# A change to a kernel

A Trainium2 kernel in Tile for eight cores. Each change is traced through the code before it is run; then its result is given, and at the end why.

## The reference

~~~python
import numpy as np
import jax
import jax.numpy as jnp
def _softmax(x, axis=-1):
    return jax.nn.softmax(x, axis=axis)
def _gelu(x):
    return jax.nn.gelu(x, approximate=True)
def _silu(x):
    return jax.nn.silu(x)
def _sigmoid(x):
    return jax.nn.sigmoid(x)
def _layernorm(x, axis=-1, eps=1e-05):
    m = jnp.mean(x, axis=axis, keepdims=True)
    v = jnp.var(x, axis=axis, keepdims=True)
    return (x - m) / jnp.sqrt(v + eps)
def _scatter_add(tgt, idx, src, axis=0):
    return tgt.at[idx].add(src)
def _segment_sum(src, seg, n):
    return jax.ops.segment_sum(src, seg, n)
kernel_name = 'mk_prb_d1_jaxref_r8_66ae17'
def setup_float32(seed: int=0):
    np.random.seed(seed)
    _w = jnp.asarray
    def _L0_attn_setup():
        import jax, jax.numpy as jnp
        import numpy as np
        HIDDEN = 256
        HEADS = 16
        HEAD_DIM = HIDDEN // HEADS
        NEG = -10000000000.0
        key = jax.random.key(0)
        k1, k2, k3 = jax.random.split(key, 3)
        x = jax.random.normal(k1, (2, 256, HIDDEN), dtype=jnp.float32)
        w_qkv = jax.random.normal(k2, (HIDDEN, 3 * HIDDEN), dtype=jnp.float32) / np.sqrt(HIDDEN)
        w_out = jax.random.normal(k3, (HIDDEN, HIDDEN), dtype=jnp.float32) / np.sqrt(HIDDEN)
        return {'x': x, 'w_qkv': w_qkv, 'w_out': w_out}
    _L0_attn_in = _L0_attn_setup()
    def _L0_ffn_setup():
        import jax, jax.numpy as jnp
        import numpy as np
        BF16 = jnp.bfloat16
        E4M3 = jnp.float8_e4m3fn
        FEATURES = 256
        HIDDEN = 1024
        B, S = (4, 256)
        def _qdot(x, w, out_dtype=BF16):
            return jnp.dot(x.astype(E4M3), w.astype(E4M3), preferred_element_type=out_dtype)
        key = jax.random.key(0)
        k1, k2, k3 = jax.random.split(key, 3)
        x = jax.random.normal(k1, (B, S, FEATURES), dtype=BF16)
        w_gating = jax.random.normal(k2, (2, FEATURES, HIDDEN), dtype=jnp.float32) / np.sqrt(FEATURES)
        w_linear = jax.random.normal(k3, (HIDDEN, FEATURES), dtype=jnp.float32) / np.sqrt(HIDDEN)
        return {'x': x, 'w_gating': w_gating, 'w_linear': w_linear}
    _L0_ffn_in = _L0_ffn_setup()
    _d = {'L0_attn_x': _L0_attn_in['x'], 'L0_attn_w_qkv': _L0_attn_in['w_qkv'], 'L0_attn_w_out': _L0_attn_in['w_out'], 'L0_ffn_w_gating': _L0_ffn_in['w_gating'], 'L0_ffn_w_linear': _L0_ffn_in['w_linear']}
    _x0 = _d['L0_attn_x']
    _d['L0_attn_x'] = jax.random.normal(jax.random.fold_in(jax.random.key(0), 1), (16, 256, 256), dtype=_x0.dtype)
    del _x0
    return _d
def reference_float32(L0_attn_x, L0_attn_w_qkv, L0_attn_w_out, L0_ffn_w_gating, L0_ffn_w_linear):
    def _L0_attn_ref(x, w_qkv, w_out):
        import jax, jax.numpy as jnp
        import numpy as np
        HIDDEN = 256
        HEADS = 16
        HEAD_DIM = HIDDEN // HEADS
        NEG = -10000000000.0
        b, s, _ = x.shape
        qkv = x @ w_qkv
        qkv = qkv.reshape(b, s, 3, HEADS, HEAD_DIM)
        q, k, v = (qkv[:, :, 0], qkv[:, :, 1], qkv[:, :, 2])
        scale = jnp.sqrt(jnp.float32(HEAD_DIM)).astype(x.dtype)
        q = q / scale
        scores = jnp.einsum('bqhd,bkhd->bhqk', q, k)
        causal_mask = jnp.arange(s)[:, None] >= jnp.arange(s)[None, :]
        scores = jnp.where(causal_mask[None, None], scores, NEG)
        attn = jax.nn.softmax(scores, axis=-1)
        out = jnp.einsum('bhqk,bkhd->bqhd', attn, v).reshape(b, s, HIDDEN)
        return out @ w_out
    def _L0_ffn_ref(x, w_gating, w_linear):
        import jax, jax.numpy as jnp
        import numpy as np
        BF16 = jnp.bfloat16
        E4M3 = jnp.float8_e4m3fn
        FEATURES = 256
        HIDDEN = 1024
        B, S = (4, 256)
        def _qdot(x, w, out_dtype=BF16):
            return jnp.dot(x.astype(E4M3), w.astype(E4M3), preferred_element_type=out_dtype)
        ff_gate = _qdot(x, w_gating[0])
        gate_value = jax.nn.gelu(ff_gate)
        ff1 = _qdot(x, w_gating[1])
        activations = gate_value * ff1
        outputs = _qdot(activations, w_linear)
        return outputs
    x = L0_attn_x
    xn = _layernorm(x, axis=-1)
    x = x + _L0_attn_ref(xn, L0_attn_w_qkv, L0_attn_w_out) + _L0_ffn_ref(xn, L0_ffn_w_gating, L0_ffn_w_linear)
    return x
_drawn_inputs = setup_float32
def setup_float32(seed=0):
    import zlib
    import numpy as np
    out = dict(_drawn_inputs(seed))
    spreads = {}
    factors = {}
    for name, (base, spread) in spreads.items():
        noise = np.random.default_rng([zlib.crc32(name.encode()), seed]).standard_normal(out[name].shape)
        drawn = base * np.exp(spread * noise) if base else spread * noise
        out[name] = jnp.asarray(drawn.astype(out[name].dtype))
    for name, factor in factors.items():
        out[name] = (out[name] * factor).astype(out[name].dtype)
    return out
def setup_inputs():
    return {k: jnp.asarray(v).astype(jnp.bfloat16) for k, v in setup_float32(0).items()}
def reference(**inputs):
    out = reference_float32(**{k: v.astype(jnp.float32) for k, v in inputs.items()})
    return jax.tree.map(lambda v: v.astype(jnp.bfloat16), out)
~~~

## The kernel

This version passes the check below.

~~~python
import contextlib
import math
from concourse import mybir
from concourse.libnrt import (
    PhysicalAddress,
    get_dma_mask_from_physical,
    logical_to_physical_core_id,
)
from concourse.masks import make_identity
ACT = mybir.ActivationFunctionType
ALU = mybir.AluOpType
ENG = mybir.EngineType
BF = mybir.dt.bfloat16
F16 = mybir.dt.float16
F32 = mybir.dt.float32
I16 = mybir.dt.int16
I32 = mybir.dt.int32
GRID = 1.5 * 2.0**30
DOWN, UP = 2.0**-8, 2.0**8
ALL8 = ("core_a", "core_b", "hbm")
def input_shard_spec():
    return {
        "L0_attn_x": (ALL8, None, None),
        "L0_ffn_w_gating": (None, None, ALL8),
        "L0_ffn_w_linear": (ALL8, None),
    }
def kernel(tc, ins, outs):
    nc = tc.nc
    x, w_qkv, w_out = ins["L0_attn_x"], ins["L0_attn_w_qkv"], ins["L0_attn_w_out"]
    w_gat, w_lin = ins["L0_ffn_w_gating"], ins["L0_ffn_w_linear"]
    out = outs[0]
    groups = [list(range(8))]
    def grid(o, i):
        nc.vector.tensor_scalar(out=o, in0=i, scalar1=GRID, scalar2=GRID, op0=ALU.add, op1=ALU.subtract)
    def scale(eng, o, i, s):
        eng.tensor_scalar(out=o, in0=i, scalar1=s, scalar2=None, op0=ALU.mult)
    with contextlib.ExitStack() as es:
        sb = es.enter_context(tc.sbuf_pool(name="sb", bufs=1))
        wk = es.enter_context(tc.sbuf_pool(name="wk", bufs=2))
        ps = es.enter_context(tc.psum_pool(name="ps", bufs=8))
        xs = [sb.tile([128, 2, 256], BF, name=f"xs{b}") for b in range(2)]
        xr = x.rearrange("b (q p) f -> p b q f", p=128)
        nc.sync.dma_start(out=xs[0][:], in_=xr[:, 0])
        nc.scalar.dma_start(out=xs[1][:], in_=xr[:, 1])
        wsh = sb.tile([128, 6, 128], BF, name="wsh")
        wgr = w_gat.rearrange("g (k p) n -> p g k n", p=128)
        wq = sb.tile([128, 2, 768], BF, name="wq")
        nc.sync.dma_start(out=wq[:], in_=w_qkv.rearrange("(k p) n -> p k n", p=128))
        nc.scalar.dma_start(out=wsh[:, 0:2, :], in_=wgr[:, 1])
        nc.sync.dma_start(out=wsh[:, 2:4, :], in_=wgr[:, 0])
        nc.sync.dma_start(out=wsh[:, 4:6, :], in_=w_lin.rearrange("p (a n) -> p a n", a=2))
        wo = sb.tile([128, 2, 256], BF, name="wo")
        nc.sync.dma_start(out=wo[:], in_=w_out.rearrange("(k p) n -> p k n", p=128))
        es.enter_context(tc.manual_schedule(engines={ENG.PE, ENG.DVE, ENG.Activation, ENG.Pool}))
        nc.scalar.preload_act_table_set("natural_log_exp_and_others")
        epst = sb.tile([128, 1], F32, name="epst")
        nc.vector.memset(epst[:], 1e-5)
        lnd = sb.tile([128, 1], F32, name="lnd")
        nc.vector.memset(lnd[:], math.log(DOWN))
        warm = sb.tile([128, 512], BF, name="warm")
        nc.vector.memset(warm[:], 0.0)
        pidx = sb.tile([128, 1], I32, name="pidx")
        nc.gpsimd.iota(pidx[:], pattern=[[0, 1]], base=0, channel_multiplier=1)
        podd = sb.tile([128, 1], I32, name="podd")
        nc.vector.tensor_scalar(out=podd[:], in0=pidx[:], scalar1=4, scalar2=1,
                                op0=ALU.logical_shift_right, op1=ALU.bitwise_and)
        ident16 = sb.tile([128, 128], F16, name="ident16")
        make_identity(nc, ident16[:])
        mh = [sb.tile([128, 1], F32, name=f"mh{i}") for i in range(2)]
        nc.vector.tensor_copy(out=mh[1][:], in_=podd[:])
        nc.vector.tensor_scalar(out=mh[0][:], in0=mh[1][:], scalar1=-1.0, scalar2=1.0, op0=ALU.mult, op1=ALU.add)
        va = [sb.tile([128, 2, 16, 18], BF, name=f"va{b}") for b in range(2)]
        for b in range(2):
            nc.gpsimd.memset(va[b][:, :, :, 16:18], DOWN)
        ident = sb.tile([128, 128], BF, name="ident")
        nc.gpsimd.tensor_copy(out=ident[:], in_=ident16[:])
        ones = sb.tile([128, 1], BF, name="ones")
        nc.vector.memset(ones[:], 1.0)
        w1 = sb.tile([128, 8, 2, 128], F16, name="w1")
        w2 = sb.tile([128, 8, 4, 128], F16, name="w2")
        land = [sb.tile([128, 8, 256], BF, name=f"land{t}") for t in range(4)]
        res = [sb.tile([128, 256], BF, name=f"res{t}") for t in range(4)]
        cc = es.enter_context(
            tc.collective(replica_groups=groups, shared_outs=[w1[:], w2[:]] + [e[:] for e in land], sems=6)
        )
        def heat(n, w=512):
            pw = ps.tile([128, 512], F32, name="pw", tag="s")
            for _ in range(n):
                nc.tensor.matmul(out=pw[:, 0:w], lhsT=warm[:, 0:128], rhs=warm[:, 0:w], start=True, stop=True)
        xh = [sb.tile([128, 2, 256], F16, name=f"xh{b}") for b in range(2)]
        xnT = [sb.tile([128, 2, 256], F16, name=f"xnT{b}") for b in range(2)]
        xq = [sb.tile([128, 2, 256], F16, name=f"xq{b}") for b in range(2)]
        qT = {(i, b, j): sb.tile([128, 256], BF, name=f"qT{i}{b}{j}") for i in range(2) for b in range(2) for j in range(2)}
        kT = {(b, j): sb.tile([128, 256], BF, name=f"kT{b}{j}") for b in range(2) for j in range(2)}
        mvs = {}
        pts = {}
        def stats(b):
            st = wk.tile([128, 2, 6], F32, name="st")
            mv = wk.tile([128, 2, 2], F32, name="mv")
            rs = wk.tile([128, 2], F32, name="rs")
            for q in range(2):
                nc.vector.bn_stats(out=st[:, q, :], in_=xs[b][:, q, :])
            mvs[b] = (st, mv, rs)
        def moments(b):
            st, mv, rs = mvs[b]
            for q in range(2):
                nc.vector.bn_aggr(out=mv[:, q, :], in_=st[:, q, :])
            nc.scalar.activation(out=rs[:], in_=mv[:, :, 1], func=ACT.Ln, bias=epst[:], scale=1.0)
            nc.scalar.activation(out=rs[:], in_=rs[:], func=ACT.Exp, scale=-0.5, bias=lnd[:])
        def norm(b):
            _, mv, rs = mvs[b]
            for q in range(2):
                nc.vector.tensor_scalar(out=xh[b][:, q, :], in0=xs[b][:, q, :], scalar1=mv[:, q, 0:1],
                                        scalar2=rs[:, q : q + 1], op0=ALU.subtract, op1=ALU.mult)
        def flip(b):
            pts[b] = ps.tile([128, 2, 256], F16, name="pt", tag="s")
            for q in range(2):
                for k in range(2):
                    nc.tensor.transpose(out=pts[b][:, k, q * 128 : (q + 1) * 128],
                                        in_=xh[b][:, q, k * 128 : (k + 1) * 128], identity=ident16[:])
        def qk(b, j, split=False):
            pqk = [ps.tile([128, 2, 256], F32, name="pqk", tag="s") for _ in range(1 + split)]
            pqk = [t[:, i, :] for i, t in zip(range(2), (pqk[0], pqk[-1]))]
            for i, c in enumerate((256, 0)):
                for k in range(2):
                    nc.tensor.matmul(out=pqk[i], lhsT=wq[:, k, c + 128 * j : c + 128 * j + 128],
                                     rhs=xnT[b][:, k, :], start=(k == 0), stop=(k == 1))
            return pqk
        def qmask(eng, i, b, j, pqk):
            if eng is nc.scalar:
                eng.activation(out=qT[i, b, j][:], in_=pqk[1], func=ACT.Copy, scale=mh[i][:])
            else:
                eng.tensor_scalar(out=qT[i, b, j][:], in0=pqk[1], scalar1=mh[i][:], scalar2=None, op0=ALU.mult)
        def kcopy(b, j, pqk):
            nc.vector.tensor_copy(out=kT[b, j][:], in_=pqk[0])
        def vproj(b):
            pv = ps.tile([128, 2, 256], F32, name="pv", tag="s")
            for u in range(2):
                for k in range(2):
                    nc.tensor.matmul(out=pv[:, u, :], lhsT=xnT[b][:, k, u * 128 : (u + 1) * 128],
                                     rhs=wq[:, k, 512:768], start=(k == 0), stop=(k == 1))
            return pv
        def vcopy(b, pv):
            nc.vector.tensor_copy(out=va[b][:, :, :, 0:16], in_=pv[:].rearrange("p u (h d) -> p u h d", h=16))
        ff1 = [sb.tile([128, 8, 256], BF, name=f"ff1{b}") for b in range(2)]
        attn = [sb.tile([128, 2, 16, 16], BF, name=f"attn{b}") for b in range(2)]
        rsum = sb.tile([128, 2, 2, 16], F32, name="rsum")
        Pt = {}
        mask = dict(compare_op=ALU.is_ge, fill=0.0, base=0, channel_multiplier=-1)
        def scores(b, d):
            P = Pt[b, d] = wk.tile([128, 4, 512], BF, name="P", bufs=6)
            s = [ps.tile([128, 512], F32, name="s", tag="s") for _ in range(4)]
            w = 256 if d < 2 else 128
            parts = [(j, h) for j in ((d,) if d < 2 else (0, 1)) for h in range(2)]
            for n, (j, h) in enumerate(parts):
                for r in range(4):
                    rr = slice(32 * r, 32 * r + 32)
                    nc.tensor.matmul(out=s[r][:, n * w : (n + 1) * w], lhsT=kT[b, j][rr, 256 - w : 384 - w],
                                     rhs=qT[h, b, j][rr, 256 - w : 256], start=True, stop=True)
            for r in range(4):
                nc.scalar.activation(out=P[:, r, :], in_=s[r][:], func=ACT.Exp, scale=0.08 * UP * UP)
                if r % 2:
                    m = P[:, r - 1 : r + 1, :].rearrange("p r (n q) -> p (r n) q", q=w)[:, :, 0:128]
                    nc.gpsimd.affine_select(out=m, in_=m, pattern=[[0, 1024 // w], [1, 128]], **mask)
        def weighted(b, j):
            O = ps.tile([128, 2, 8, 17], F32, name="O", tag="s")
            for r in range(4):
                for h in range(2):
                    g = 2 * r + h
                    hd = 8 * j + g
                    nc.tensor.matmul(out=O[:, 0, g, :], lhsT=Pt[b, j][:, r, h * 256 : h * 256 + 128],
                                     rhs=va[b][:, 0, hd, 0:17], start=True, stop=True)
                    nc.tensor.matmul(out=O[:, 1, g, :], lhsT=Pt[b, j][:, r, h * 256 + 128 : h * 256 + 256],
                                     rhs=va[b][:, 0, hd, 0:17], start=True, stop=False)
                    c = (2 * j + h) * 128
                    nc.tensor.matmul(out=O[:, 1, g, :], lhsT=Pt[b, 2][:, r, c : c + 128],
                                     rhs=va[b][:, 1, hd, 0:17], start=False, stop=True)
            rl = rsum[:, b, :, 8 * j : 8 * j + 8]
            nc.vector.reciprocal(out=rl, in_=O[:, :, :, 16])
            nc.vector.tensor_tensor(out=attn[b][:, :, 8 * j : 8 * j + 8, :], in0=O[:, :, :, 0:16],
                                    in1=rl.unsqueeze(3).broadcast_to([128, 2, 8, 16]), op=ALU.mult)
        def up(b, m2):
            pf = ps.tile([128, 2, 256], F32, name="pf", tag="s")
            for i in range(2):
                for k in range(2):
                    nc.tensor.matmul(out=pf[:, i, :], lhsT=w1[:, 2 * m2 + i, k, :], rhs=xq[b][:, k, :],
                                     start=(k == 0), stop=(k == 1))
            scale(nc.vector, ff1[b][:, 2 * m2 : 2 * m2 + 2, :], pf[:], UP)
        act = [[sb.tile([128, 4, 128], F16, name=f"act{t}{h}") for h in range(2)] for t in range(4)]
        gl = {}
        def gate(t, h):
            pf = ps.tile([128, 4, 128], F32, name="pg", tag="s")
            for i in range(4):
                for k in range(2):
                    nc.tensor.matmul(out=pf[:, i, :], lhsT=w2[:, 4 * h + i, k, :],
                                     rhs=xq[t // 2][:, k, (t % 2) * 128 : (t % 2) * 128 + 128],
                                     start=(k == 0), stop=(k == 1))
            g = gl[t, h] = wk.tile([128, 4, 128], BF, name="g", bufs=8)
            nc.scalar.activation(out=g[:], in_=pf[:], func=ACT.Gelu_apprx_tanh, scale=UP * UP)
        def glu(t):
            for h in range(2):
                nc.vector.tensor_tensor(out=act[t][h][:], in0=gl[t, h][:],
                                        in1=ff1[t // 2][:, 4 * h : 4 * h + 4, (t % 2) * 128 : (t % 2) * 128 + 128],
                                        op=ALU.mult)
            for h in range(2):
                grid(act[t][h][:].bitcast(I16), act[t][h][:].bitcast(I16))
        wos = sb.tile([128, 2, 256], BF, name="wos")
        attnT = [sb.tile([128, 2, 256], BF, name=f"attnT{b}") for b in range(2)]
        pt2 = {}
        def turn(b, evac=True):
            pt = pt2[b] = ps.tile([128, 2, 256], BF, name="pt2", tag="s")
            for k in range(2):
                for q in range(2):
                    nc.tensor.transpose(out=pt[:, k, q * 128 : (q + 1) * 128],
                                        in_=attn[b][:, q, 8 * k : 8 * k + 8, :].rearrange("p h d -> p (h d)"),
                                        identity=ident[:])
            if evac:
                turned(b)
        def turned(b):
            nc.vector.tensor_copy(out=attnT[b][:], in_=pt2[b][:])
        py = {}
        def outproj(t):
            py[t] = ps.tile([128, 256], F32, name="py", tag="s")
            for k in range(2):
                nc.tensor.matmul(out=py[t][:], lhsT=attnT[t // 2][:, k, (t % 2) * 128 : (t % 2) * 128 + 128],
                                 rhs=wos[:, k, :], start=(k == 0), stop=False)
        def down(t):
            for m in range(8):
                nc.tensor.matmul(out=py[t][:], lhsT=act[t][m // 4][:, m % 4, :],
                                 rhs=w2[:, m, 2:4, :].rearrange("p a n -> p (a n)"), start=False, stop=(m == 7))
        def finish(t):
            nc.vector.scalar_tensor_tensor(out=res[t][:], in0=py[t][:], scalar=UP * UP, in1=xs[t // 2][:, t % 2, :],
                                           op0=ALU.mult, op1=ALU.add)
        okm = sb.tile([128, 64], BF, name="okm")
        count = sb.tile([1, 1], I32, name="count")
        def check():
            r = rsum[:].rearrange("p b t h -> p (b t h)")
            scale_ok = dict(out=okm[:], in0=r)
            nc.vector.tensor_scalar(scalar1=1e-30, scalar2=None, op0=ALU.is_ge, **scale_ok)
            nc.vector.scalar_tensor_tensor(scalar=1e30, in1=okm[:], op0=ALU.is_le, op1=ALU.mult, **scale_ok)
        def tally():
            pc = ps.tile([1, 64], F32, name="pc", tag="s")
            nc.tensor.matmul(out=pc[:], lhsT=ones[:], rhs=okm[:], start=True, stop=True)
            return pc
        def tallied(pc):
            with nc.allow_low_precision(reason="a count of at most 8192 is exact"):
                nc.vector.tensor_reduce(out=count[:], in_=pc[:], axis=mybir.AxisListType.X, op=ALU.add)
        hm = sb.tile([128, 4], F32, name="hm")
        def guarded(b, j, h):
            q = wk.tile([128, 4, 256], BF, name="gq")
            nc.vector.tensor_tensor(out=q[:], in0=qT[h, b, j][:].unsqueeze(1).broadcast_to([128, 4, 256]),
                                    in1=hm[:].unsqueeze(2).broadcast_to([128, 4, 256]), op=ALU.mult)
            s = [ps.tile([128, n, 512 // n], F32, name="gs", tag="s") for n in (2, 2, 4)]
            for i in range(2):
                nc.tensor.matmul(out=s[i][:], lhsT=kT[b, j][:, 0:128], rhs=q[:, 2 * i : 2 * i + 2, :],
                                 start=True, stop=True)
            nc.tensor.matmul(out=s[2][:], lhsT=kT[b, j][:, 128:256], rhs=q[:, :, 128:256], start=True, stop=True)
            def causal(lo, hi):
                for m in (lo[:, :, 0:128], hi):
                    nc.gpsimd.affine_select(out=m, in_=m, pattern=[[0, 4], [1, 128]], compare_op=ALU.is_ge, fill=-1e30,
                                            base=0, channel_multiplier=-1)
            lo = wk.tile([128, 4, 256], F32, name="glo")
            hi = wk.tile([128, 4, 128], F32, name="ghi")
            for i in range(2):
                nc.scalar.activation(out=lo[:, 2 * i : 2 * i + 2, :], in_=s[i][:], func=ACT.Copy)
            nc.scalar.activation(out=hi[:], in_=s[2][:], func=ACT.Copy)
            causal(lo, hi[:])
            nc.vector.tensor_tensor(out=lo[:, :, 128:256], in0=lo[:, :, 128:256], in1=hi[:], op=ALU.max)
            tr = wk.tile([128, 32, 32], F32, name="gtr")
            nc.vector.transpose(out=tr[:].rearrange("p c k -> p (c k)"), in_=lo[:].rearrange("p r q -> p (r q)"))
            m1 = wk.tile([128, 32], F32, name="gm1")
            nc.vector.tensor_reduce(out=m1[:], in_=tr[:], axis=mybir.AxisListType.X, op=ALU.max)
            m4 = wk.tile([32, 4, 32], F32, name="gm4")
            for a in range(4):
                nc.vector.tensor_copy(out=m4[:, a, :], in_=m1[32 * a : 32 * a + 32, :])
            mx = wk.tile([32, 32], F32, name="gmx")
            nc.vector.tensor_reduce(out=mx[:], in_=m4[:].rearrange("p a c -> p c a"), axis=mybir.AxisListType.X,
                                    op=ALU.max)
            mb = wk.tile([32, 32, 32], F32, name="gmb")
            nc.vector.tensor_copy(out=mb[:], in_=mx[:].unsqueeze(2).broadcast_to([32, 32, 32]))
            mt = wk.tile([128, 4, 256], F32, name="gmt")
            nc.vector.transpose(out=mt[0:32].rearrange("p r q -> p (r q)"), in_=mb[:].rearrange("p c k -> p (c k)"))
            for a in range(1, 4):
                nc.vector.tensor_copy(out=mt[32 * a : 32 * a + 32], in_=mt[0:32])
            dl = wk.tile([128, 4, 256], F32, name="gdl")
            dh = wk.tile([128, 4, 128], F32, name="gdh")
            for i in range(2):
                nc.vector.tensor_tensor(out=dl[:, 2 * i : 2 * i + 2, :], in0=s[i][:], in1=mt[:, 2 * i : 2 * i + 2, :],
                                        op=ALU.subtract)
            nc.vector.tensor_tensor(out=dh[:], in0=s[2][:], in1=mt[:, :, 128:256], op=ALU.subtract)
            causal(dl, dh[:])
            pl = wk.tile([128, 4, 256], BF, name="gpl")
            ph = wk.tile([128, 4, 128], BF, name="gph")
            nc.scalar.activation(out=pl[:], in_=dl[:], func=ACT.Exp, scale=0.25 * UP * UP)
            nc.scalar.activation(out=ph[:], in_=dh[:], func=ACT.Exp, scale=0.25 * UP * UP)
            O = ps.tile([128, 2, 4, 17], F32, name="go", tag="s")
            for r in range(4):
                hd = 8 * j + 2 * r + h
                for u in range(2):
                    nc.tensor.matmul(out=O[:, u, r, :], lhsT=pl[:, r, u * 128 : (u + 1) * 128],
                                     rhs=va[b][:, 0, hd, 0:17], start=True, stop=u == 0)
                nc.tensor.matmul(out=O[:, 1, r, :], lhsT=ph[:, r, :], rhs=va[b][:, 1, hd, 0:17],
                                 start=False, stop=True)
            rl = wk.tile([128, 2, 4], F32, name="grl")
            nc.vector.reciprocal(out=rl[:], in_=O[:, :, :, 16])
            nc.vector.tensor_tensor(
                out=attn[b][:, :, 8 * j : 8 * j + 8, :].rearrange("p u (r h) d -> p u r h d", h=2)[:, :, :, h, :],
                in0=O[:, :, :, 0:16], in1=rl[:].unsqueeze(3).broadcast_to([128, 2, 4, 16]), op=ALU.mult)
        wh = [sb.tile([128, n, 128], F16, name=f"wh{i}") for i, n in enumerate((2, 4))]
        def share(i, w):
            grid(wh[i][:].bitcast(I16), wh[i][:].bitcast(I16))
            cc.remote_dma_broadcast_einops(w[:], wh[i][:], remote_sem=cc.sems[i], repeat="R p a n -> S p R a n")
        heat(8)
        stats(0)
        moments(0)
        stats(1)
        moments(1)
        norm(0)
        flip(0)
        heat(2)
        norm(1)
        for i in range(2):
            nc.scalar.activation(out=wh[i][:], in_=wsh[:, 2 * i : 2 + 4 * i, :], func=ACT.Copy, scale=DOWN)
        nc.vector.tensor_copy(out=xnT[0][:], in_=pts[0][:])
        p00 = qk(0, 0, split=True)
        share(0, w1)
        flip(1)
        p01 = qk(0, 1)
        kcopy(0, 0, p00)
        qmask(nc.scalar, 0, 0, 0, p00)
        qmask(nc.scalar, 1, 0, 0, p00)
        nc.vector.tensor_copy(out=xnT[1][:], in_=pts[1][:])
        share(1, w2)
        cc.wait_inc(cc.sems[0], 16, acquire=[w1[:]])
        cc.wait_inc(cc.sems[1], 16, acquire=[w2[:]])
        scores(0, 0)
        p10 = qk(1, 0)
        heat(1)
        kcopy(0, 1, p01)
        qmask(nc.vector, 0, 0, 1, p01)
        qmask(nc.vector, 1, 0, 1, p01)
        scores(0, 2)
        grid(xq[0][:].bitcast(I16), xnT[0][:].bitcast(I16))
        kcopy(1, 0, p10)
        qmask(nc.vector, 0, 1, 0, p10)
        qmask(nc.vector, 1, 1, 0, p10)
        up(0, 0)
        pv0 = vproj(0)
        up(0, 1)
        scores(0, 1)
        vcopy(0, pv0)
        p11 = qk(1, 1)
        pv1 = vproj(1)
        kcopy(1, 1, p11)
        qmask(nc.vector, 0, 1, 1, p11)
        qmask(nc.vector, 1, 1, 1, p11)
        grid(xq[1][:].bitcast(I16), xnT[1][:].bitcast(I16))
        vcopy(1, pv1)
        scores(1, 0)
        up(0, 2)
        up(0, 3)
        weighted(0, 0)
        scores(1, 2)
        up(1, 0)
        weighted(0, 1)
        scale(nc.vector, wos[:], wo[:], DOWN * DOWN)
        up(1, 1)
        scores(1, 1)
        turn(0)
        up(1, 2)
        up(1, 3)
        gate(0, 0)
        gate(0, 1)
        weighted(1, 0)
        gate(1, 0)
        gate(1, 1)
        glu(0)
        weighted(1, 1)
        gate(2, 0)
        gate(2, 1)
        check()
        outproj(0)
        pc = tally()
        down(0)
        glu(1)
        tallied(pc)
        finish(0)
        gate(3, 0)
        gate(3, 1)
        safe = nc.values_load(count[0:1, 0:1], engines=(ENG.Pool, ENG.Activation, ENG.PE, ENG.DVE),
                              min_val=0, max_val=8192)
        with tc.If(safe <= 8192, preferred_fallthrough_block=True):
            nc.vector.tensor_reduce(out=hm[:], in_=ident[:].rearrange("p (r d) -> p r d", r=4),
                                    axis=mybir.AxisListType.X, op=ALU.add)
            for b in range(2):
                for j in range(2):
                    for h in range(2):
                        guarded(b, j, h)
            turn(0)
            outproj(0)
            down(0)
            finish(0)
        turn(1, evac=False)
        outproj(1)
        down(1)
        glu(2)
        turned(1)
        outproj(2)
        down(2)
        glu(3)
        finish(1)
        outproj(3)
        finish(2)
        down(3)
        finish(3)
        outr = out.rearrange("(r b) (q p) f -> p r (b q) f", r=8, p=128)
        for arm in tc.SwitchCoreId([ENG.Pool, ENG.SP]):
            rank = arm.logical % 8
            root = logical_to_physical_core_id(arm.logical - rank, arm.node_id_4)
            if rank:
                pa = PhysicalAddress.from_phys(root, node_id=arm.node_id_4)
                dm = get_dma_mask_from_physical(arm.pa.phys, root)
                for t in range(4):
                    cc.remote_dma(land[t][:, rank, :], res[t][:], remote_sem=cc.sems[2 + t],
                                  pid=pa.pnc, routing_id=pa.rid, dma_engine_mask=dm)
            else:
                cc.wait_entry_barrier(synchronizes=[land[0][:]])
                n = 0
                for r in range(1, 8):
                    src = logical_to_physical_core_id(arm.logical + r, arm.node_id_4)
                    n += get_dma_mask_from_physical(src, root).bit_count()
                for t in range(4):
                    nc.sync.dma_start(out=outr[:, 0, t, :], in_=res[t][:])
                    cc.wait_inc(cc.sems[2 + t], n, acquire=[land[t][:]])
                    nc.sync.dma_start(out=outr[:, 1:8, t, :], in_=land[t][:, 1:8, :])
~~~

## The check

Each version is built for the chip and then run in the instruction-level simulator with its race detector on. The run must end, and the outputs must be finite and agree with the reference within bounds. A version can fail by a data race, a semaphore race, a deadlock, NaN or inf, wrong values, a read of memory that it has not written, or a refusal by the build. The simulator fills memory that was never written with NaN and refuses most reads of bytes that still belong to an earlier tile. Tile gives a tile its slot at its first write; tiles of one tag take their slots in the order in which the code first writes them, while other ready work may be reordered; a deadlock over slots is found when the kernel is built.

## Change 1, to the kernel above

~~~diff
--- before.py
+++ after.py
@@ -389,7 +389,7 @@
         gate(3, 1)
         safe = nc.values_load(count[0:1, 0:1], engines=(ENG.Pool, ENG.Activation, ENG.PE, ENG.DVE),
                               min_val=0, max_val=8192)
-        with tc.If(safe <= 8192, preferred_fallthrough_block=True):
+        with tc.If(safe < 0, preferred_fallthrough_block=True):
             nc.vector.tensor_reduce(out=hm[:], in_=ident[:].rearrange("p (r d) -> p r d", r=4),
                                     axis=mybir.AxisListType.X, op=ALU.add)
             for b in range(2):
~~~

### Trace

1. The diff has one hunk. The predicate of the `tc.If` changes from `safe <= 8192` to `safe < 0`. The body, the tiles, tags, semaphores and shapes are unchanged. What changes is when the body runs: `guarded(b, j, h)` for eight triples, then `turn(0)`, `outproj(0)`, `down(0)`, `finish(0)`.

2. Which values can `safe` take? `check()` makes `okm` from `rsum`, [128, 64]: `is_ge` 1e-30 gives 0 or 1, and the second instruction multiplies by `is_le` 1e30. `tally()` sums 128 partitions with `ones`, giving [1, 64] with each at most 128; `tallied` adds 64 columns, at most 8192, into I32 `count`. The load declares `min_val=0, max_val=8192`. So `safe <= 8192` holds for every value, and `safe < 0` for none. Before, the body always ran; now it never runs.

3. Is the predicate itself legal? It is a register compared with a constant, the same form as before. A fold by the builder to "never" would give the same effect. No printed line refuses it.

4. Does skipping the body leave something unwritten? The body writes `hm`, its own `wk` and `ps` tiles, `attn`, `attnT[0]`, `py[0]`, `res[0]`. `hm` and the `g*` tiles are read only inside `guarded`. `attn[b]` is written outside by `weighted(b, 0)` and `weighted(b, 1)`: heads 0-7 and 8-15, both u. `attnT[0]` is written by `turn(0)` after `scores(1, 1)`. `res[0]` is written by `finish(0)` before the `values_load`. So later `turn(1, evac=False)`, `outproj(1)` (reads `attnT[0]`) and the sends of `res[0]` have writers. No NaN fill is reached.

5. Do waits go missing with the body? No `cc` call stands in it; `cc.sems[0..5]` are touched only outside. Tile makes the synchronization for the If on both paths, and the slot order at build is the same because the body is still traced. Nothing here closes into a deadlock or race.

6. So the output now rests on the fast attention. Does it compute what the reference asks? `rs` is exp(-0.5 ln(var+eps) + ln DOWN), so `xh` is the normalized input times 2^-8. `qT` and `kT` carry 2^-8 each, their product 2^-16. The reference divides q by sqrt(16) = 4, so the exponent must be 0.25 * 2^16 * product. `guarded` has `scale=0.25 * UP * UP`. `scores` has `scale=0.08 * UP * UP`. UP*UP = 2^16, so the fast path's exponent is 0.08 q.k against 0.25 q.k, a factor 0.32.

7. Does something later undo 0.08? `weighted` divides by the ones column `O[:, :, :, 16]`, which cancels factors common to a row, not a changed temperature. The DOWN in `va[..., 16:18]` matches the 2^-8 in V. `wos` at DOWN*DOWN and `finish` at UP*UP concern scale only. Nothing restores the exponent. Would the guard have caught it? It tests only row sums between 1e-30 and 1e30, and the condition can no longer be met.

8. How large is the error? xn is about unit, w_qkv is divided by 16, so q and k entries are near unit normal and q.k over 16 terms has spread 4. The true logit has spread 1, the fast one 0.32. For n visible keys, the squared weight difference sums to about (e + e^0.1 - 2e^0.32)/n = (2.72 + 1.11 - 2.75)/n, about 1.07/n. That is about 0.09 at n = 128, and several tenths in early rows; row 0 is exact. Averaged over 256 rows, 1/n is about 0.024, so rms is about 0.16, and `w_out` (divided by 16) preserves it. The output's own spread is near 1.2, so the error is over 10 percent in rms. bf16 rounding is far below that. The bound is not printed, but this lies well above rounding.

9. Are all rows affected? Before, `guarded` overwrote `attn` for both b, all j and h, and `finish(0)` was redone; t = 1, 2, 3 used the corrected `attn` or, for t = 1, `attnT[0]` from the second `turn(0)`. Now all four blocks on all eight cores carry the 0.08 softmax. Everything stays finite: exponents are small and row sums positive.

10. Weighing: no race, missing writer or wait was found. The fault met on every schedule is the wrong softmax temperature reaching the output, since the path with 0.25 is never taken. The forecast is finite wrong values; the remaining doubt is the width of the bound.

Verdict before the run: it gives wrong values (chance of passing: 8 in 100).

### Result

The version gave wrong values.

~~~text
AssertionError: relative error 9.766068e-02 > 2e-2
assert 0.09766068080220455 < 0.02
~~~

## Trying a fix

Steps 6 to 8 already found this fault. The measured 0.0977 against the bound 0.02 is the error of a softmax whose exponent in `scores` uses 0.08 where 0.25 is due. With `safe < 0` that output is never replaced by the body, so the constant itself has to be right.

~~~diff
--- before.py
+++ after.py
@@ -159,5 +159,5 @@
                                      rhs=qT[h, b, j][rr, 256 - w : 256], start=True, stop=True)
             for r in range(4):
-                nc.scalar.activation(out=P[:, r, :], in_=s[r][:], func=ACT.Exp, scale=0.08 * UP * UP)
+                nc.scalar.activation(out=P[:, r, :], in_=s[r][:], func=ACT.Exp, scale=0.25 * UP * UP)
                 if r % 2:
                     m = P[:, r - 1 : r + 1, :].rearrange("p r (n q) -> p (r n) q", q=w)[:, :, 0:128]
~~~

With 0.25 the fast exponent equals the one in `guarded`, and `weighted` divides by the row sum, so the fast path computes the reference softmax. No maximum is subtracted, but logits of spread near 1 stay far below the exponent's overflow, and masked entries are filled with 0 after the exponential. Tiles, order and waits are unchanged. The remaining risk is a second numerical slip in the fast path that the body used to cover. Chance of passing: 93 in 100.

The patched version passed the check.

The pass confirms that `scale=0.25 * UP * UP` in `scores` brings the fast softmax within the bound while `safe < 0` still skips the body; the patched version was not run on a chip. The patch cures the fault and adds no order. What stays given up is the recomputation in `guarded`, which subtracts a maximum: no value of `count` can now call it. Restoring `safe <= 8192` would be another place, but would take the change back.

## Why change 1 failed

The rule comes from the code and the reference: the values of a path whose result is always replaced are not tested by a passing run, and the path must compute the reference once the replacement stops. The 0.08 line already stands in the first passing kernel. There `safe <= 8192`, true for every possible count, protected the output, because `guarded` always overwrote every head of `attn`. A chip would be harmed too, since the same code computes the same wrong exponent there; not run.

The trace in hindsight. Step 2 (the body never runs) and step 6 (0.08 against 0.25) decided it. One number is false. Step 8 says "the error is over 10 percent in rms"; the measured relative error is 9.77 percent, taken here as an rms figure, since the message does not name its norm. Its own figures, 0.16 over 1.2, give 13 percent; likely the 1.07/n estimate is too large for early rows with few visible keys. The error is about 4.9 times the bound, which settles the doubt over its width. Step 7 says that the guard tests row sums; `rsum` holds the reciprocals of the row sums times DOWN, which does not change its conclusion. Step 5 assumed that "Tile makes the synchronization for the If on both paths"; both runs reached the comparison, so no deadlock or race stopped them, and the patched version passed with the body still skipped.

To carry over. When a guard's predicate changes, work out the guard variable's range to see whether the body now always or never runs, then check whether the path left alone computes the reference, its scale constants included.
